# A change to a kernel

A Trainium2 kernel in raw Bass. Each change is traced through the code before it is run; then its result is given, and at the end why.

## The inputs

From the reference program:

~~~python
kernel_name = 'mk_audio_tower_d1_tok_audfeat256_r4_b17c08'
~~~

The reference program's inputs, by name, type and shape:

~~~text
x: float32 [32, 750, 64]
L0_tok_A_log: float32 [3, 64, 64]
L0_tok_D: float32 [3, 64]
L0_tok_W_dbc: float32 [3, 129, 64]
L0_tok_W_dt: float32 [3, 64, 1]
L0_tok_b_dt: float32 [3, 64]
L0_attn_Wqkv: float32 [192, 64]
L0_attn_bqkv: float32 [192]
L0_attn_Wproj: float32 [64, 64]
L0_attn_bproj: float32 [64]
L0_attn_temperature: float32 [1, 8, 1, 1]
L0_ffn_gate_w: float32 [64, 16]
L0_ffn_gate_b: float32 [16]
L0_ffn_w1: float32 [16, 64, 128]
L0_ffn_w2: float32 [16, 64, 128]
L0_ffn_w3: float32 [16, 128, 64]
~~~

## The kernel

This version passes the check below. Parts that the changes do not touch are left out, as marked.

~~~python
from contextlib import ExitStack
import concourse.bass as bass
from concourse import mybir
ALU = mybir.AluOpType
ACT = mybir.ActivationFunctionType
AXX = mybir.AxisListType.X
AXXY = mybir.AxisListType.XY
F32 = mybir.dt.float32
F32R = mybir.dt.float32r
BF16 = mybir.dt.bfloat16
I32 = mybir.dt.int32
BATCH, SEQ, C = 32, 750, 64
GROUPS, NB = 2, 8
# ... lines 14 to 24 left out
NQ = GROUPS * NB // 2
# ... lines 26 to 71 left out
def program(nc, a, out):
    SCALE = float(D) ** 0.25
    with ExitStack() as ctx:
# ... lines 75 to 166 left out
        def attended(n):
            return bank[5 if n % 2 else 6]
        def features_bank(n, f):
            return (bank[2], bank[3], attended(n), bank[4 if n % 2 else 5])[f]
        def of_heads(t, at, count):
            return t[:, :, at:at + (D + 1) * count].rearrange("p u (h d) -> p u h d", d=D + 1)[:, :, :, 0:D]
        def dispatchT(r):
            return bank[5 if r in LATE else 7][0:2 * NE, 128:128 + QC]
        sT = two(0, CW) + two(2 * CW, CW)
        dT = two(4 * CW, QC)
        hidT = [hidden[:, CW * i:CW * i + CW] for i in range(8)]
        xw = [hidden[:, CW * i:CW * i + CW] for i in range(8, 12)]
        wx = big[:, 0:NE * CW].rearrange("p (e c) -> p e c", e=NE)
        dispatched = nc.dram_tensor("dispatched", (2, NE, 2 * NB * TOK), F32, kind="Internal").ap()
        waited = sem("waited")
        params_in = sem("params_in")
        later_in = sem("later_in")
        staged = sem("staged")
        zeroed = sem("zeroed")
        blank_v = sem("blank_v")
        setup_v, setup_a, setup_p = sem("setup_v"), sem("setup_a"), sem("setup_p")
        x_in = [sem(f"x_in{i}") for i in range(13)]
        rw_p, mx_p, s_p, b_p, pl_p = sem("rw_p"), sem("mx_p"), sem("s_p"), sem("b_p"), sem("pl_p")
        abs_a, relu_a, exp_a, log_a, one_a = sem("abs_a"), sem("relu_a"), sem("exp_a"), sem("log_a"), sem("one_a")
        dk_a, sel_a, rw_a, sm_a = sem("dk_a"), sem("sel_a"), sem("rw_a"), sem("sm_a")
        p_v, t_v, y_v = sem("p_v"), sem("t_v"), sem("y_v")
        bu_v, sc_v, hc_v = sem("bu_v"), sem("sc_v"), sem("hc_v")
        sum_g, cor_g, dl_g, u_g = sem("sum_g"), sem("cor_g"), sem("dl_g"), sem("u_g")
        yp_g, xa_g = sem("yp_g"), sem("xa_g")
        rw_d = sem("rw_d")
        c_d, s_d = ([sem(f"{k}_d{i}") for i in range(2)] for k in "cs")
        dec_v, dec_p, dec_a = sem("dec_v"), sem("dec_p"), sem("dec_a")
        more_p, more_a, more_v, more_g = sem("more_p"), sem("more_a"), sem("more_v"), sem("more_g")
        cen1_p, var1_p, csq1_a, dev1_a, xn1_v = sem("cen1_p"), sem("var1_p"), sem("csq1_a"), sem("dev1_a"), sem("xn1_v")
        cen2_p, var2_p, csq2_a, dev2_a, xn2_v = sem("cen2_p"), sem("var2_p"), sem("csq2_a"), sem("dev2_a"), sem("xn2_v")
        qkv_p, qkv_v = sem("qkv_p"), sem("qkv_v")
        nrm_v, nrm_a = sem("nrm_v"), sem("nrm_a")
        qf_v, qf_g, kf_g = sem("qf_v"), sem("qf_g"), sem("kf_g")
        lin_a = sem("lin_a")
        ones_g = sem("ones_g")
        kv_p, kt_v, kc_p, kv_a = sem("kv_p"), sem("kt_v"), sem("kc_p"), sem("kv_a")
        kz_g = sem("kz_g")
        hd_v, fw_g = sem("hd_v"), sem("fw_g")
        qt_p, qt_a = sem("qt_p"), sem("qt_a")
        at_p = sem("at_p")
        rec_a = sem("rec_a")
        att_v = sem("att_v")
        pr_p, pr_v = sem("pr_p"), sem("pr_v")
        gt_p, gt_v, gt_a = sem("gt_p"), sem("gt_v"), sem("gt_a")
        lg_v, ls_v = sem("lg_v"), sem("ls_v")
        dt_p, dt_a = sem("dt_p"), sem("dt_a")
        h1_p, h2_p = sem("h1_p"), sem("h2_p")
        silu_a = sem("silu_a")
        dw_d, wx_d = [sem(f"dw_d{i}") for i in range(2)], [sem(f"wx_d{i}") for i in range(NE // SHARE)]
        xw_g = sem("xw_g")
        hid_v = sem("hid_v")
        down_p = sem("down_p")
        add_v = sem("add_v")
        out_d = sem("out_d")
        first = [(packed[:, :], a["packed"]), (wtok[:, :, :], a["w_tok"]), (AT[:, :, :], a["alogT"])]
        later = []
        for k in range(2):
            blk = slice(64 * k, 64 * k + 64)
            later += [(wqkv[blk, 192 * k:192 * k + 192], a["wqkv"]),
                      (gatew[blk, NE * k:NE * k + NE], a["gate_w"])]
        later += [(t[:, :], a[n]) for t, n in (
            (bqkv, "bqkv"), (bproj, "bproj"), (gateb, "gate_b"), (floor, "floor"), (ridx, "ridx"),
            (centering, "centering"), (averaging, "averaging"))]
        later += [(w3[:, :, :], a["w3"])]
        blocked = [(wproj[32 * g + 16 * b:32 * g + 16 * b + 16, 64 * b:64 * b + 64], a["wproj"][16 * g:16 * g + 16, :])
                   for g in range(FTN) for b in range(2)]
        PARAMS, LATER = 16 * len(first), 16 * (len(later) + len(blocked))
        X_PARTS = [(750 * i, 750 * i + 750) for i in range(4)] + [(3000, 6000)]\
            + [(750 * i, 750 * i + 750) for i in range(8, 16)]
        DECV, DECP, DECA = 9, 7, 8
        DP = [p * DECP - (p == NP - 1) for p in range(NP)]
        SLOT_UNITS = [MORE * n for n in UB]
        MP, MV, MG = ([1 + k * n for n in SLOT_UNITS] for k in (2, 3, 2))
        MA = [1 + MORE * (UB[p] + p) for p in range(NP + 1)]
        NRV, NRA, GTN = 5, 3, 14
# ... lines 247 to 253 stand in the diff
        BANK2 = [(2, 3, 7)[i % 3] if i < FF else (2, 3, 7, 5)[i % 4] for i in range(TURNS)]
        def turn_before(banks, i):
            return next((k for k in range(i - 1, -1, -1) if banks[k] == banks[i]), -1)
        def stages(t):
            return [t - i if 0 <= t - i < NQ else None for i in range(6)]
        def xcols(l, c, w):
            return big[:, X_AT[l] + c:X_AT[l] + c + w]
        def unit(n):
            p = PH[n]
            l, c, _ = PHASES[p]
            return p, l, WIDTH[l], xcols(l, c + (n - UB[p]) * WIDTH[l], WIDTH[l])
        def of(t, n):
            at = 750 * (n % RING)
            return t[:, at:at + WIDTH[PHASES[PH[n]][0]]]
        def pooled(n):
            p, q = PH[n], n - UB[PH[n]]
            l, c, _ = PHASES[p]
            if l == 0:
                return xcols(1, (c // 750 + q) * 375, 375)
            if l == 1:
                return xcols(2, (c // 750 + q) * 374, 374).rearrange("p (b t) -> p b t", b=2)
            at = (c // 748 + q) * 4 * TOK
            return resid[:, at:at + 4 * TOK].rearrange("p (b t) -> p b t", b=4)[:, :, 0:NT]
        def source(p, n):
            if PHASES[p][0] == 1:
                return (p - 4) * 2 + (n - UB[p]) // 2, 2 * (n - UB[4]) + 1
            return p - 2, UB[p - 2] + 2 * (n - UB[p]) + 1
        def chain(n):
            p = PH[n] if n >= 0 else -1
            if n < 0 or p + 1 >= NP or PHASES[p][2] != 4:
                return None, None
            return p + 1, n - UB[p]
        def brief(n):
            return n - (LAST - 2) if n in (LAST - 2, LAST - 1) else None
        def straight(n):
            return 0 if n == -2 else None
        def last_of(n):
            return PH[n] if n >= 0 and n + 1 == UB[PH[n] + 1] else None
        def after(eng, sem, value):
            if value > 0:
                eng.wait_ge(sem, value)
        def halves(t, l):
            if l == 0:
                s = t[:, 0:750].rearrange("p (t k) -> p t k", k=2)
                return s[:, :, 0], s[:, :, 1]
            s = t[:, 0:750].rearrange("p (b t) -> p b t", b=2)[:, :, 0:374].rearrange("p b (t k) -> p b t k", k=2)
            return s[:, :, :, 0], s[:, :, :, 1]
        def parts(t, l):
            return t[:, 0:375] if l == 0 else t[:, 0:374].rearrange("p (b t) -> p b t", b=2)
        def seqs(t, l):
            return t[:, 0:WIDTH[l]].rearrange("p (b t) -> p b t", t=LEN[l])
        def wait_alone(eng, sem, value):
            eng.wait_ge(sem, value)
            eng.sem_inc(waited, 1)
        block = ctx.enter_context(nc.Block())
        @block.sync
        def _(sp):
            def load(i):
                lo, hi = X_PARTS[i]
                g, at = divmod(lo, NB * SEQ)
                sp.dma_start(big[:, X_AT[0] + lo:X_AT[0] + hi], a["x"][:, g, at:at + hi - lo]).then_inc(x_in[i], 16)
            def landed(k):
                for m, sems in zip(EVENTS[k], (c_d, s_d)):
                    if m is not None and m >= Z_OF:
                        sp.wait_ge(s_d[m % 2], 32 * ((m - Z_OF) // 2 + 1))
                    elif m is not None:
                        sp.wait_ge(sems[m % 2], 32 * (m // 2 + 1))
            def spread_rows(k):
                i, written = k % 2, 16 * sum(2 for e in EVENTS[:k + 1] for m in e if m is not None)
                sp.wait_ge(rw_a, k + 1)
                if k > 1:
                    landed(k - 2)
                for m, row, at, count in zip(EVENTS[k], (0, 4), (0, 64), (4, 2)):
                    if m is not None:
                        half = unit(m % Z_OF)[2] // 2
                        for c in range(2):
                            sp.dma_start(rowsd[i, row:row + count, half * c:half * c + half],
                                         rowsT[i][at + 32 * c:at + 32 * c + count, 0:half]).then_inc(rw_d, 16)
                sp.wait_ge(rw_d, written)
                c_of, s_of = EVENTS[k]
# ... lines 334 to 381 left out
            def spread(j):
# ... lines 383 to 385 left out
                for e in range(0, NE, SHARE):
                    if j == 0:
                        sp.wait_ge(qt_p, 2 * FTN * NQ)
                        sp.wait_ge(kv_p, 2 * NQ)
# ... lines 390 to 401 left out
            for r in range(NQ // 2):
                keep(r)
            spread(0)
            for r in range(NQ // 2, NQ):
# ... lines 406 to 408 left out
            for r in range(NQ):
                store(r)
            sp.wait_ge(out_d, 16 * NQ)
        @block.tensor
        def _(pe):
# ... lines 414 to 621 left out
            def dispatch_transposed(r):
                pe.wait_ge(gt_v, r * GTN + GTN)
                if r + 1 < NQ:
# ... lines 625 to 643 left out
            def second_center(r):
                pe.wait_ge(pr_v, r + 1)
                pe.wait_ge(xn1_v, min(r + 3, NQ))
# ... lines 647 to 684 left out
            def q_features(n):
# ... lines 686 to 691 left out
                pe.wait_ge(qkv_v, 4 * min(r + 2, NQ))
# ... lines 693 to 720 left out
            def project(r):
                pe.wait_ge(att_v, 2 * r + 2)
                pe.wait_ge(dev1_a, 2 * min(r + 3, NQ))
# ... lines 724 to 744 left out
            def other_ups(expert):
# ... lines 746 to 749 left out
                if expert == 1:
                    pe.wait_ge(lg_v, NQ)
                for b in range(2):
                    up(w2, expert, b, xw[expert % 4][:, 0:hi - lo], bank[BANK2[i + b]], h2_p)
            def first_ups():
                pe.wait_ge(staged, 64)
                pe.wait_ge(att_v, 2 * NQ - 1)
                pe.wait_ge(qt_a, 2 * FTN * NQ)
                ups(0)
            def attention():
                pe.wait_ge(xa_g, UNITS)
                pe.wait_ge(more_g, MG[NP])
                for t in range(2, PERIODS):
# ... lines 763 to 776 left out
                    if ln2 is not None:
                        if ln2 + 1 == NQ:
                            first_ups()
                        project(ln2)
                    if gate is not None:
                        if gate + 1 == NQ:
# ... lines 783 to 805 left out
            def experts():
# ... lines 807 to 816 left out
                for expert in range(0, NE * len(CHUNKS), 2):
                    if expert == NE:
                        pe.wait_ge(dt_a, NQ)
# ... lines 820 to 827 left out
                    if expert + 1 in LATE_STEPS:
                        dispatch_transposed(LATE_STEPS[expert + 1])
# ... lines 830 to 850 left out
        def _(act):
# ... lines 852 to 1089 left out
            def attention():
# ... lines 1091 to 1093 left out
                for t in range(2, PERIODS):
# ... lines 1095 to 1099 left out
                    if gate is not None and gate + 1 < NQ:
# ... lines 1101 to 1126 left out
            def experts():
                act.preload_act_table(ACT.Silu)
                for j, (lo, hi) in enumerate(CHUNKS):
                    w = hi - lo
                    for i in range(j * FF, j * FF + FF):
# ... lines 1132 to 1134 left out
                        if i % 2 and i // 2 in LATE_STEPS:
                            dispatch_transposed(LATE_STEPS[i // 2])
                        if i == LAST_EXP:
                            act.preload_act_table_set("natural_log_exp_and_others")
                            gate_exponentials(NQ - 1)
# ... lines 1140 to 1154 left out
        def _(v):
# ... lines 1156 to 1445 left out
                v.wait_ge(nrm_a, r * NRA + 3)
                norm_step(r, 3, v.tensor_tensor(norm, norm, over(fscale[0:TP, :], QU, 1), ALU.mult))
                norm_step(r, 4, v.tensor_tensor(heads(r, 72), heads(r, 72), bc(norm[:, :, 8:16], D), ALU.mult))
                norm_step(r, 5, v.tensor_tensor(heads(r, 0), heads(r, 0), bc(norm[:, :, 0:8], D), ALU.mult))
            def q_products(r):
                after(v, qt_p, 2 * FTN * (r - 1))
                products(v, qF[r % 2], heads(r, 0)).then_inc(qf_v, 1)
            def moments(n):
                v.wait_ge(kv_p, n + 1)
                after(v, kc_p, n)
                v.wait_ge(fw_g, 2)
                v.tensor_tensor(kvT, bank[4][:, 0:2 * FT], featw[:, :], ALU.mult).then_inc(kt_v, 1)
            def attend(n):
                r = n // 2
                v.wait_ge(rec_a, 2 * n + 2)
                dst = attT[r % 2][:, TOK * (n % 2):TOK * (n % 2) + TOK]
                v.tensor_tensor(dst, attended(n)[:, 0:TOK], dst, ALU.mult).then_inc(att_v, 1)
            def residual(r):
                v.wait_ge(pr_p, r + 1)
                x = resid[:, QC * r:QC * r + QC]
                v.scalar_tensor_tensor(x, bank[1][:, 0:QC], bproj[:, :], x, ALU.add, ALU.add).then_inc(pr_v, 1)
            def logits(r):
                l, m1 = lg[r % 2], small[:, 0, :]
                v.wait_ge(gt_p, r + 1)
                after(v, gt_v, (r - 1) * GTN)
                after(v, ls_v, 2 * r)
                v.tensor_tensor(l, bank[7][0:TP, 0:QU * NE].rearrange("p (u e) -> p u e", e=NE),
                                over(gateb[0:TP, :], QU, 1), ALU.add).then_inc(lg_v, 1)
                v.wait_ge(lg_v, r + 1)
                v.tensor_reduce(m1, l, AXX, ALU.max).then_inc(ls_v, 1)
                v.wait_ge(ls_v, 2 * r + 1)
                v.tensor_tensor(l, l, bc(m1, NE), ALU.subtract).then_inc(ls_v, 1)
            def attention():
                v.wait_ge(more_g, MG[NP])
                for t in range(2, PERIODS):
                    ln1, qkvs, att, ln2, gate, _ = stages(t)
                    ends = gate is not None and gate not in LATE
                    if ends:
                        first_mask, second_mask, weights = gating(gate)
                    if ln2 is not None:
                        attend(2 * ln2 + 1)
                    if qkvs is not None:
                        qkv_bias(qkvs, 0)
                        qkv_bias(qkvs, 1)
                    if att == 0:
                        qkv_bias(qkvs, 2)
                        qkv_bias(qkvs, 3)
                    if att in EARLY:
                        q_products(att)
                    if att is not None:
                        moments(2 * att)
                    if qkvs is not None and att != 0:
                        qkv_bias(qkvs, 2)
                        qkv_bias(qkvs, 3)
                    if ln2 is not None:
                        residual(ln2)
                    if gate is not None:
                        logits(gate)
                    if qkvs is not None:
                        qk_sums(qkvs)
                    if att is not None:
                        moments(2 * att + 1)
                    if qkvs is not None:
                        qk_scale(qkvs)
                    if ends:
                        first_mask(ln2)
                        second_mask()
                    elif ln2 is not None:
                        second_normalized(ln2)
                    if att is not None:
                        attend(2 * att)
                    if ends:
                        weights(ln1)
                    elif ln1 is not None:
                        first_normalized(ln1)
            def experts():
                late = [part for r in LATE for part in gating(r)]
                def add(j):
                    lo, hi = CHUNKS[j]
                    v.wait_ge(down_p, NE * (j + 1))
# ... lines 1526 to 1532 stand in the diff
                    after(v, down_p, i // 2 - 3)
                    v.tensor_tensor(hidT[i % 8][:, 0:hi - lo], bank[BANK2[i]][:, 0:hi - lo], sT[i % 4][:, 0:hi - lo], ALU.mult)\
                        .then_inc(hid_v, 1)
                    if i >= FF and i % FF == 3:
                        add(i // FF - 1)
                add(len(CHUNKS) - 1)
            setup()
            for n in range(-2, UNITS):
                period(n)
            attention()
            experts()
        @block.gpsimd
        def _(pool):
            pool.sem_inc(more_g, 1)
            def softplus(n):
                _, _, w, _ = unit(n)
                d, e = of(delta, n), E[n % 2][:, 0:w]
                pool.wait_ge(log_a, n + 1)
                pool.wait_ge(relu_a, n + 1)
                pool.tensor_tensor(d, d, R[:, 0:w], ALU.add).then_inc(sum_g, 1)
                pool.wait_ge(one_a, 2 * n + 2)
                pool.tensor_tensor(e, e, W[:, 0:w], ALU.subtract).then_inc(cor_g, 1)
                pool.wait_ge(cor_g, n + 1)
                pool.tensor_tensor(d, d, e, ALU.add).then_inc(dl_g, 1)
            def inputs(n):
                _, _, _, x = unit(n)
                pool.wait_ge(dl_g, n + 1)
                pool.tensor_tensor(of(u, n), of(delta, n), x, ALU.mult).then_inc(u_g, 1)
            def first_part(n):
                pool.wait_ge(y_v, n + 1)
                pool.wait_ge(hc_v, STATIC * n + 1)
                pool.tensor_tensor(pooled(n), seqs(y0T[n % 3], 2), seqs(hC[n % 2][0], 2), ALU.add).then_inc(yp_g, 1)
            def neighbours(n):
                pool.wait_ge(y_v, n + 1)
                even, odd = halves(y0T[n % 3], unit(n)[1])
                after(pool, xa_g, n)
                pool.tensor_tensor(parts(pT, unit(n)[1]), even, odd, ALU.add).then_inc(yp_g, 1)
            def add(n):
                l = unit(n)[1]
                pool.wait_ge(yp_g, n + 1)
                if l < 2:
                    pool.wait_ge(sm_a, TAKEN[n])
                    pool.tensor_tensor(pooled(n), pooled(n), parts(pT, l), ALU.add).then_inc(xa_g, 1)
                else:
                    pool.wait_ge(hc_v, STATIC * (n + 1))
                    pool.tensor_tensor(pooled(n), pooled(n), seqs(hC[n % 2][1], 2), ALU.add).then_inc(xa_g, 1)
            def more_slots(p):
                l, _, U = PHASES[p]
                last = UB[p + 1] - 1
                m = pool.value_load(count[0:1, p:p + 1], min_val=0, max_val=NS)
                with pool.If(m > STATIC):
                    pool.wait_ge(xa_g, last + 1)
                    with pool.Fori(0, MORE) as i:
                        for q in range(U):
                            x = pooled(UB[p] + q)
                            wait_alone(pool, more_v, i * (3 * U) + (MV[p] + 3 * q + 3))
                            wait_alone(pool, more_g, i * (2 * U) + (MG[p] + 2 * q))
                            if l < 2:
                                even, odd = halves(hC[last % 2][1], l)
                                pool.tensor_tensor(parts(pT, l), even, odd, ALU.add).then_inc(more_g, 1)
                                wait_alone(pool, more_g, i * (2 * U) + (MG[p] + 2 * q + 1))
                                pool.tensor_tensor(x, x, parts(pT, l), ALU.add).then_inc(more_g, 1)
                            else:
                                pool.tensor_tensor(x, x, seqs(hC[last % 2][1], l), ALU.add).then_inc(more_g, 2)
                with pool.Else():
                    pool.sem_inc(more_g, 2 * MORE * U)
                pool.nop()
            def period(n):
                new = n > 0 and last_of(n - 1) is not None
                if n >= LAST - 1:
                    first_part(n - 1)
                    add(n - 1)
                    if new:
                        more_slots(last_of(n - 1))
                if 0 <= n + 1 < UNITS:
                    softplus(n + 1)
                if 1 < n < LAST - 1 and PH[n - 2] == PH[n - 1]:
                    add(n - 2)
                if n < LAST - 1 and new:
                    neighbours(n - 1)
# ... lines 1613 to 1641 left out
            def attention():
# ... lines 1643 to 1647 left out
                for r in range(NQ):
# ... lines 1649 to 1761 left out
~~~

## The check

Each version is built for the chip and then run in the instruction-level simulator with its race detector on. The run must end, and the outputs must be finite and agree with the reference within bounds. A version can fail by a data race, a semaphore race, a deadlock, NaN or inf, wrong values, a read of memory that it has not written, or a refusal by the build. The simulator fills memory that was never written with NaN and refuses most reads of bytes that still belong to an earlier tile. The race detector takes semaphore waits and drains, with what follows from them, as order. Queue order serves between TensorE's matmuls and transposes, except in the row-tile case below; on another engine it does not order a compute instruction's write after an earlier compute instruction's read, whatever the distance. It also counts as data races, when nothing orders them, two engines on one PSUM bank and 32-partition quadrant, reads included; two matmuls from different row tiles of one tiling mode into one bank and quadrant; and two Pool instructions in which different Q7 cores both read or both write the same 16 partitions, the cores being counted from each operand's start partition. A wait on an engine's compute instruction covers its earlier compute instructions. Most reads of SBUF or PSUM bytes last written under another tensor's name are refused, padding included.

## Change 1, to the kernel above

~~~diff
--- before.py
+++ after.py
@@ -247,7 +247,7 @@
         FF = NE * 2
         PERIODS = NQ + 4
         LATE = [NQ - 2, NQ - 1]
-        LATE_STEPS = {5: NQ - 2, 9: NQ - 1}
+        LATE_STEPS = {8: NQ - 2, 11: NQ - 1}
         LAST_EXP = 7
         TURNS = FF * len(CHUNKS)
         BANK1 = [6, 4] + [(0, 1, 6)[i % 3] for i in range(TURNS - 2)]
@@ -1526,7 +1526,7 @@
                     v.tensor_tensor(resid[:, lo:hi], resid[:, lo:hi], bank[4][:, 0:hi - lo], ALU.add).then_inc(add_v, 1)
                 for i in range(TURNS):
                     lo, hi = CHUNKS[i // FF]
-                    if i and i % 2 == 0 and late:
+                    if i >= 8 and i % 2 == 0 and late:
                         late.pop(0)()
                     v.wait_ge(silu_a, i + 1)
                     v.wait_ge(h2_p, i + 1)
~~~

### Trace

1. The hunks.
 - Hunk 1 changes the keys of `LATE_STEPS` from 5 and 9 to 8 and 11. They place `dispatch_transposed(NQ - 2)` and `dispatch_transposed(NQ - 1)` in the expert phases of TensorE and ScalarE. It touches `bank[5]` at columns 128 on, `dT`, and the semaphores `dt_p`, `dt_a` and `gt_v`.
 - Hunk 2 changes the VectorE guard from `if i and ...` to `if i >= 8 and ...`, so that the late gating parts start at turn 8. It touches `gt_v` and the gating tiles.

2. Constants. `NQ = GROUPS * NB // 2` is 2 * 8 // 2 = 8, so `LATE` is [6, 7] and `LATE_STEPS` is {8: 6, 11: 7}. `NE` is left out. `FF = NE * 2` turns make one chunk, two per expert.

3. Late parts on VectorE. `late = [part for r in LATE for part in gating(r)]` holds 2 * 3 = 6 parts, since `first_mask, second_mask, weights = gating(gate)` unpacks three. Formerly they were popped at i = 2, 4, 6, 8, 10, 12. They are now popped at i = 8, 10, 12 for r = 6 and at 14, 16, 18 for r = 7. All six are popped provided TURNS exceeds 18, so `gt_v` still has a path to 8 * 14 = 112.

4. Do the later parts come before the TensorE wait? `dispatch_transposed(r)` has `pe.wait_ge(gt_v, r * GTN + GTN)`, which is 98 for r = 6 and 112 for r = 7. A call placed at expert 8 (turns 16 and 17) follows the part at i = 12, and one at expert 11 (turns 22 and 23) follows the part at i = 18. The intended spacing between VectorE and TensorE is plausible.

5. Does TensorE actually reach both keys? Its loop is `for expert in range(0, NE * len(CHUNKS), 2)`, so `expert` takes 0, 2, 4, 6, 8, 10 and so on. The test is `if expert + 1 in LATE_STEPS: dispatch_transposed(LATE_STEPS[expert + 1])`.
 - First trips: `expert + 1` is 1, then 3. Neither is a key.
 - Middle trips: expert 4 gives 5 and expert 8 gives 9, the old keys. Neither is a key now.
 - Expert 10 gives 11, so r = 7 is issued.
 - Last trip: again an odd value.
 The value is always odd, so key 8 is never met. The printed loop never issues the transposes of r = 6 on TensorE.

6. Could another TensorE call serve r = 6? In `attention()` the gate stages lead up to `if gate + 1 == NQ`, and the lines after it are left out. The VectorE `attention()` excludes gates in `LATE` from its `gating` calls, so `gt_v` for r = 6 reaches 98 only in `experts()`. A TensorE wait for 98 inside attention would come ahead of the expert matmuls that VectorE needs to reach turn 12, so it would hang too. The only printed late call is the odd-keyed one.

7. ScalarE walks every turn: `if i % 2 and i // 2 in LATE_STEPS: dispatch_transposed(LATE_STEPS[i // 2])`. Turn 17 gives i // 2 = 8, so it does call for r = 6. Turn 23 gives 11 and calls for r = 7. The two engines therefore disagree: ScalarE expects two late transposes and TensorE supplies one.

8. Could the single late `dt_p` signal satisfy both ScalarE calls? The ScalarE body is left out. If its waits count dispatches, r = 6 could be met by the signal meant for r = 7 when TensorE gets that far, but r = 7 then needs one more signal that nothing sends. If TensorE cannot get to expert 10 while ScalarE stands at turn 17, the stop comes there. Either way `dt_a` does not get its last increment.

9. The wait that depends on it is printed: `if expert == NE: pe.wait_ge(dt_a, NQ)` asks for 8. With one late dispatch missing, at most 7 can be completed. TensorE stops there and issues no second-chunk ups, so `silu_a`, `h2_p`, `down_p` and `out_d` stop advancing. SyncE's `spread(...)` and `sp.wait_ge(out_d, 16 * NQ)` stand behind the same data.

10. A second place is `if i == LAST_EXP: ... gate_exponentials(NQ - 1)` on ScalarE at i = 7. The `weights` part for r = 6 moved from VectorE turn 6 to turn 12. Does the exponential for r = 7 wait on it? The body is left out, so this stays open. If it does, VectorE's `v.wait_ge(silu_a, i + 1)` before turn 12 closes a cycle with ScalarE at turn 7. That would also be a hang.

11. Bank 5 as the landing place: `BANK2` uses bank 5 only for i >= FF, and with the first-chunk placement nothing printed puts a new second-ups write there. No earlier race is shown.

12. Weighing. The parity miss in step 5 is certain on every schedule, and it starves the ScalarE dispatch and the `dt_a` wait. The possible cycle at turn 7 has the same kind of outcome. The forecast is a deadlock in the expert phase.

Verdict before the run: it deadlocks (chance of passing: 3 in 100).

### Result

The version deadlocked.

~~~text
DeadlockException: Deadlock detected!
simulate(): machine quiescent with 14 timeline(s) still parked — deadlock:
  Core 0: PE waits for ACT, ACT waits for PE.
  The program has branches, so an instruction said to be still to come may never run.
  Core 0: PE is stuck at I-3745 (Matmult, kernel.py:737): silu_a (Sem202) is 18 and must be >= 19. ACT I-6625 (Activation, kernel.py:1134) would add 1, but comes 3 instructions after I-6621, where ACT is stuck; 173 more instructions would add to it.
  Core 0: ACT is stuck at I-6621 (EventSemaphore, just before kernel.py:1026): dt_p (Sem198) is 6 and must be >= 7. PE I-3769 (Matmult, kernel.py:628) would add 1, but comes 18 instructions after I-3745, where PE is stuck.
  Core 0: PL is stuck at I-11754 (TensorTensor, kernel.py:1664): h2_p (Sem201) is 20 and must be >= 22. PE I-3749 (Matmult, kernel.py:737) would add 1, but comes 3 instructions after I-3745, where PE is stuck; 171 more instructions would add to it.
  Core 0: DVE is stuck at I-9812 (EventSemaphore, just before kernel.py:1534): silu_a (Sem202) is 18 and must be >= 19. ACT I-6625 (Activation, kernel.py:1134) would add 1, but comes 3 instructions after I-6621, where ACT is stuck; 173 more instructions would add to it.
  Core 0: SP is stuck at I-516 (DMACopy, kernel.py:380): dt_a (Sem199) is 6 and must be >= 7. ACT I-6622 (Activation, kernel.py:1026) would add 1
~~~

## Trying a fix

Step 5 found it: TensorE never meets key 8. Hence ACT, after the 18th silu_a (turn 17), awaits dt_p 7; PE awaits silu_a 19 before I-3769, its next dispatch. An odd key is needed; 7 separates the bank 5 transposes further than 9.

~~~diff
--- before.py
+++ after.py
@@ -248,5 +248,5 @@
         PERIODS = NQ + 4
         LATE = [NQ - 2, NQ - 1]
-        LATE_STEPS = {8: NQ - 2, 11: NQ - 1}
+        LATE_STEPS = {7: NQ - 2, 11: NQ - 1}
         LAST_EXP = 7
         TURNS = FF * len(CHUNKS)
~~~

TensorE meets keys 7 and 11 at experts 6 and 10; ScalarE at turns 15 and 23. The VectorE part at turn 12 needs 12 counts of silu_a and h2_p, likely already issued by expert 6, going by h2_p at 20 near expert 10. That tight margin is the main risk. The silu_a 19 wait orders the first bank 5 read, before the 17th silu_a, ahead of the second dispatch. Chance of passing: 86 in 100.

The patched version passed the check.

The run confirms that both engines now reach both dispatches, and the turn 12 margin that the forecast feared holds in the simulator; the patched version was not run on a chip. The patch cures the fault without an added wait. It gives up one expert of the delay asked for NQ - 2: 7 in place of 8, still later than 5. What the forecast calls likely rests on left-out lines.

## Why change 1 failed

A key of `LATE_STEPS` must be a value that both loops test. The rule comes from the printed loops and the message: ScalarE's `i // 2` takes every expert index, TensorE's `expert + 1` only odd ones. The original keys 5 and 9 were odd, which protected these lines. A chip would hang too: the Trainium skill's page on debugging hangs lists unsatisfiable semaphore waits as a cause (not run).

The trace in hindsight. The forecast of a deadlock was right, and step 5 decided it. Step 7 placed ScalarE's call at the right turn.

Step 9 is false on the stopping point: "TensorE stops there" names the `dt_a` wait at `expert == NE`, but TensorE stopped earlier, in front of its remaining late dispatch. Its bound of "at most 7" holds: `dt_a` stood at 6. Step 8 had left that earlier stop open, and the result settles it.

Step 10's doubt about turn 7 is settled, since ScalarE got well past it. VectorE waited at turn 18, past the sixth pop, so step 3's count holds. Steps 6, 8 and 10 leaned on left-out lines. Step 11's bank check was not reached in the failing run; the patched version, with its first dispatch at another expert, showed no race on bank 5.

To carry over. When a table of steps is read by several engines' loops, list the values each loop's test can take, including its stride and offset, and check that every new key is met on every engine that signals or waits.
